# A change to a kernel

A Trainium2 kernel in raw Bass. Each change is traced through the code before it is run; then its result is given, and at the end why.

## The inputs

From the reference program:

~~~python
kernel_name = 'mk_adaln_d1_jaxref_r8_3d2d8e'
~~~

The reference program's inputs, by name, type and shape:

~~~text
L0_attn_input_states: float32 [4, 512, 256]
L0_attn_mask: int32 [1, 1, 256]
L0_attn_W_in: float32 [8512, 256]
L0_attn_conv_w: float32 [4352, 4]
L0_attn_conv_b: float32 [4352]
L0_attn_dt_bias: float32 [64]
L0_attn_A_log: float32 [64]
L0_attn_D: float32 [64]
L0_attn_norm_w: float32 [4096]
L0_attn_W_out: float32 [256, 4096]
L0_ffn_gate_w: float32 [64, 256]
L0_ffn_experts_w1: float32 [64, 176, 256]
L0_ffn_experts_w2: float32 [64, 256, 176]
L0_ffn_shared_gate_up: float32 [704, 256]
L0_ffn_shared_down: float32 [256, 352]
L0_c: float32 [4, 256]
L0_wmod: float32 [256, 1536]
~~~

## The kernel

This version passes the check below. Parts that the changes do not touch are left out, as marked.

~~~python
from contextlib import ExitStack
import numpy as np
import concourse.bass as bass
from concourse import mybir
P = 128
F32 = mybir.dt.float32
F32R = mybir.dt.float32r
U32 = mybir.dt.uint32
ALU = mybir.AluOpType
ACT = mybir.ActivationFunctionType
AX_X = mybir.AxisListType.X
BATCH, SEQ, EMB = 4, 512, 256
HEADS, HEAD_DIM, STATE, TAPS, CHUNK = 64, 64, 128, 4, 32
INTER = HEADS * HEAD_DIM
EXPERTS, EXP_INNER, TOP_K = 64, 176, 6
SHARED_INNER = 2 * EXP_INNER
EPS = 1e-5
TOKENS = BATCH * SEQ
KE = EMB // P
TILES = SEQ // P
PAIRS = INTER // P
CPT = P // CHUNK
SEG = HEADS * CHUNK
SEG_UNIT = 2 * SEQ
UNITS_PER_TILE = SEG // SEG_UNIT
HPU = SEG_UNIT // CHUNK
IN_COLS = 2 * KE * P
NW_AT, D_AT, TAP_AT = 0, 1, 2
SCALARS = TAP_AT + TAPS + 1
W1_COLS = KE * EXP_INNER
IHALF = EXP_INNER // 2
ECOLS = W1_COLS + 2 * EMB
HALVES = 2
BPH = BATCH // HALVES
SH_CHUNKS = -(-SHARED_INNER // P)
UNITS = SH_CHUNKS * BPH
GTILES = TOKENS // P
ETILES = (TOKENS * TOP_K) // P + EXPERTS
EROWS = ETILES * P
DEEP = 4
ZERO_COLS = EROWS * EMB // (BATCH * PAIRS // 2 * P)
TINY = -1.0
def constants():
    k = np.arange(P)
    same = (k[:, None] // CHUNK) == (k[None, :] // CHUNK)
    ident = np.eye(P)
    later = same & (k[:, None] > k[None, :])
    upto = (k[:, None] % CHUNK) <= np.arange(CHUNK)
    return np.concatenate([ident, later, same, upto, (upto - 1.0) * 1e30, np.ones((P, P))], 1).astype(np.float32)
def routing_constants():
    k = np.arange(P)
    return np.concatenate([k[:, None] < k[None, :], (k[:, None] <= k[None, :])[:, :EXPERTS],
                           np.tile(np.arange(ETILES), (P, 1)), np.tile(np.arange(GTILES) * P, (P, 1))], 1).astype(np.float32)
def program(nc, x_t, in_w, out_w, scalars, bc_w, bc_conv, dt_w, dt_bias, a_log, c_t, mod_w, gate_w, shared_w,
            shared_d, expert_w, const, route_const, grouped, outputs, out_t):
    ctx = ExitStack()
    with ctx:
        def sem(name):
            return ctx.enter_context(nc.semaphore(name))
        START = {"wi_lo": 2, "wo_lo": 2, "gate": 2, "y_done": 2, "out_mm": 2, "y_sq": 2, "y_hi": 2, "attn_res": 1,
# ... lines 61 to 65 left out
        def sb(name, shape, dt=F32, on=ctx):
            return on.enter_context(nc.sbuf_tensor(name, shape, dt))
        CONSTS = 4 * P + 2 * CHUNK
# ... lines 69 to 97 left out
        RC = P + EXPERTS + ETILES + GTILES
        rconst = sb("rconst", [P, RC])
        before, upto_e = rconst[:, 0:P], rconst[:, P:P + EXPERTS]
        tile_no = rconst[:, P + EXPERTS:P + EXPERTS + ETILES]
        steps_of_p = rconst[:, P + EXPERTS + ETILES:RC]
        zeros_out = sb("zeros_out", [P, ZERO_COLS])
        with ExitStack() as part:
# ... lines 105 to 127 left out
        with ExitStack() as part:
# ... lines 129 to 155 left out
            last_of = sb("last_of", [P, 1], on=part)
            passed = sb("passed", [P, ETILES], on=part)
            owner_no = sb("owner_no", [P, ETILES], U32, on=part)
            pos = sb("pos", [P, GTILES, EXPERTS], on=part)
            key = sb("key", [P, GTILES, EXPERTS], on=part)
# ... lines 161 to 203 left out
        bank = [ctx.enter_context(nc.psum_tensor(f"bank{i}", [P, SEQ], F32)) for i in range(8)]
# ... lines 205 to 210 left out
        S = {}
# ... lines 212 to 226 left out
        def tile_pair(a, n, h):
            return a[bass.ds((DEEP * n + 2 * h) * P, 2 * P), :].rearrange("(t p) n -> p t n", p=P)
        def modcol(which, k, b):
            return mod[:, which * KE + k, bass.ds(b, 1)]
        grouped_rows = grouped.rearrange("(r n) -> r n", n=EMB)
        SETUP = 17 * 16
        @block.sync
        def _(sp):
            for dst, src in ((consts[:, :], const), (cvec[:, :, :], c_t), (modw[:, :, :], mod_w),
                             (scal[:, :, :], scalars), (bcw[:, :, :, :], bc_w), (bcc[:, :, :], bc_conv),
                             (dtw[:, :, :], dt_w), (dtb[:, :], dt_bias),
                             (alog[:, :], a_log.partition_broadcast(P)), (gatew[:, :, :], gate_w),
                             (rconst[:, :], route_const), (shw[:, :, :], shared_w), (shd[:, :, :], shared_d)):
                sp.dma_start(dst, src).then_inc(S["setup"], 16)
            for b in range(BATCH):
                x = slice(b * SEQ, (b + 1) * SEQ)
                sp.dma_start(x_all[:, :, x], x_t[:, :, x]).then_inc(S["setup"], 16)
            sp.wait_ge(S["zeros_set"], 1)
            with sp.Fori(0, BATCH) as b:
                with sp.Fori(0, PAIRS // 2) as jj:
                    sp.dma_start(grouped.rearrange("(c p n) -> c p n", p=P, n=ZERO_COLS)
                                 [bass.ds(b * (PAIRS // 2) + jj, 1), :, :].rearrange("a p n -> p (a n)"), zeros_out[:, :])\
                        .then_inc(S["xs_zero"], 16)
                    for par in range(2):
                        g = b * PAIRS + 2 * jj + par
                        sp.wait_ge(S["wi_lo"], START["wi_lo"] + g - 1)
                        sp.dma_start(wi[:, par, :], in_w[bass.ds(2 * jj + par, 1), :, :].rearrange("a p n -> p (a n)"))\
                            .then_inc(S[f"wi{par}"], 16)
                        sp.wait_ge(S["wo_lo"], START["wo_lo"] + g - 1)
                        sp.dma_start(wo[:, par, :], out_w[bass.ds(2 * jj + par, 1), :, :].rearrange("a p n -> p (a n)"))\
                            .then_inc(S[f"wo{par}"], 16)
            def load(n, h):
                i_ = DEEP * n + 2 * h
                owners = [sp.value_load(owner_no[0:1, bass.ds(i_ + c, 1)], min_val=0, max_val=EXPERTS - 1) for c in range(2)]
                for c, e in enumerate(owners):
                    sp.wait_ge(S["w_lo"], START["w_lo"] + i_ + c - 3)
                    sp.wait_ge(S["w2_lo"], START["w2_lo"] + i_ + c - 3)
                    sp.dma_start(ew[:, 2 * h + c, :], expert_w[bass.ds(e, 1), :, :].rearrange("a p n -> p (a n)"))\
                        .then_inc(S[f"w_in{2 * h + c}"], 16)
            def store(n, h):
                sp.wait_ge(S["row_done"], START["row_done"] + DEEP * n + 2 * h + 2)
                sp.dma_start(tile_pair(outputs, n, h), y_rows[:, 2 * h:2 * h + 2, :]).then_inc(S[f"row_out{h}"], 16)
            sp.wait_ge(S["owners"], 1)
            for n in range(2):
                for h in range(2):
                    load(n, h)
            with sp.Fori(1, ETILES // DEEP - 1) as n:
                for h in range(2):
                    store(n - 1, h)
                    load(n + 1, h)
            for n in (ETILES // DEEP - 2, ETILES // DEEP - 1):
                for h in range(2):
                    store(n, h)
            for b in range(BATCH):
                sp.wait_ge(S["final"], START["final"] + (b + 1) * TILES * KE)
                sp.dma_start(out_t[:, :, b * SEQ:(b + 1) * SEQ], x_all[:, :, b * SEQ:(b + 1) * SEQ]).then_inc(S["stored"], 16)
            sp.wait_ge(S["stored"], 16 * BATCH)
        @block.tensor
        def _(pe):
            mm = nc.tensor.matmul
            def split_mm(out, w_hi, w_lo, x_hi, x_lo, first, last):
                mm(out, w_hi, x_hi, start=first, stop=False)
                mm(out, w_hi, x_lo, start=False, stop=False)
                return mm(out, w_lo, x_hi, start=False, stop=last)
            def norm(phase):
                def mean(b):
                    r = phase * BATCH + b
                    if r >= 2:
                        pe.wait_ge(S["centred"], (r - 1) * KE)
                    for k in range(KE):
                        i = mm(p_mean[r % 2][:, :], ones, x_all[:, k, b * SEQ:(b + 1) * SEQ], start=k == 0, stop=k == KE - 1)
                    i.then_inc(S["mean"], 1)
                mean(0)
                for b in range(BATCH):
# ... lines 301 to 308 left out
                    i.then_inc(S["variance"], 1)
            def slot(b, j, par, do_in=True, do_mid=True, do_out="mid"):
                g = b * PAIRS + j
                x = bass.ds(b * SEQ, SEQ)
# ... lines 313 to 360 left out
            with pe.Fori(0, BATCH) as b:
# ... lines 362 to 375 left out
                for t in range(TILES):
                    i = mm(p_out[0][:, t * P:(t + 1) * P], bcf[:, 0, t * P:(t + 1) * P], bcf[:, 1, t * P:(t + 1) * P],
                           start=True, stop=True)
                i.then_inc(S["g_mm"], 1)
                with pe.Fori(0, TILES) as t:
                    for n in range(UNITS_PER_TILE):
                        r = (b * TILES + t) * UNITS_PER_TILE + n
                        pe.wait_ge(S["mov_lo"], r + 1)
                        for c in range(2):
# ... lines 385 to 387 left out
                            heads = bass.ds(t * HEADS + n * HPU + c * (HPU // 2), HPU // 2)
                            mm(bank[4 * n + c][:, :], later_r, hi, start=True, stop=False)
                            mm(bank[4 * n + c][:, :], later_r, lo, start=False, stop=False)
                            mm(bank[4 * n + c][:, :], ident_r, mask_r[:, None, :].broadcast_to([P, HPU // 2, CHUNK]),
                               start=False, stop=True).then_inc(S["seg_mm"], 1)
                            mm(bank[4 * n + 2 + c][:, :], same_r, hi, start=True, stop=False)
                            mm(bank[4 * n + 2 + c][:, :], same_r, lo, start=False, stop=False)
                            for part_ in (at_hi, at_lo):
# ... lines 396 to 410 left out
                pe.wait_ge(S["ssq_done"], START["ssq_done"] + (b + 1) * PAIRS)
                mm(p_hid[:, :], ones, ssq[:, :], start=True, stop=True).then_inc(S["ssq_mm"], 1)
            pe.wait_ge(S["attn_res"], START["attn_res"] + BATCH * KE)
            norm(1)
            for b in range(BATCH):
# ... lines 416 to 426 left out
                for t in range(TILES):
                    x = slice(b * SEQ + t * P, b * SEQ + (t + 1) * P)
                    for k in range(KE):
                        o = bank[5 + t // 2][:, (t % 2) * EMB + k * P:(t % 2) * EMB + (k + 1) * P]
                        mm(o, h_hi[:, k, x], ident_r, start=True, stop=False)
                        i = mm(o, h_lo[:, k, x], ident_r, start=False, stop=True)
                i.then_inc(S["h_turned"], 1)
            pe.wait_ge(S["taken"], BATCH)
# ... lines 435 to 437 left out
            for g in range(GTILES):
                o = p_rank[g // 8][:, (g % 8) * EXPERTS:(g % 8 + 1) * EXPERTS]
                i = mm(o, before_r[:, :], taken_r[:, g, :], start=True, stop=g == 0)
                for c in range(g):
                    i = mm(o, ones_r[:, :], taken_r[:, c, :], start=False, stop=c == g - 1)
            i.then_inc(S["rank_mm"], 1)
            pe.wait_ge(S["tiles_done"], 1)
            mm(p_offset[:, 0:EXPERTS], tiles_row[0:EXPERTS, :], before[0:EXPERTS, 0:EXPERTS], start=True, stop=True)
            mm(p_offset[0:EXPERTS, EXPERTS:EXPERTS + 8], upto_e[0:EXPERTS, :], tiles_row[0:EXPERTS, 0:8],
               start=True, stop=True).then_inc(S["offset_mm"], 1)
            pe.wait_ge(S["passed"], 1)
            mm(p_owner[:, 0:ETILES], ones[0:EXPERTS, :], passed[0:EXPERTS, :], start=True, stop=True)\
                .then_inc(S["owner_mm"], 1)
            pe.wait_ge(S["setup_lo"], 5)
            pe.wait_ge(S["h_copied"], BATCH)
            pe.wait_ge(S["owners"], 1)
            def down(u, w_hi, w_lo, rows, q, first=False, last=False):
                hi, lo = hw_hi[0:rows, q, :], hw_lo[0:rows, q, :]
                pe.wait_ge(S["hw_hi"], START["hw_hi"] + u + 1)
                for k in range(KE):
                    w = slice(k * P, (k + 1) * P)
                    mm(p_moe[q * KE + k][:, :], w_hi[0:rows, w], hi, start=first, stop=False)
                    mm(p_moe[q * KE + k][:, :], w_lo[0:rows, w], hi, start=False, stop=False)
                pe.wait_ge(S["weighted"], START["weighted"] + u + 1)
                for k in range(KE):
                    i = mm(p_moe[q * KE + k][:, :], w_hi[0:rows, k * P:(k + 1) * P], lo, start=False, stop=last)
                i.then_inc(S["expert_mm"], 1)
            with pe.Fori(0, HALVES) as hf:
                base = hf * UNITS
                pe.wait_ge(S["result"], START["result"] + hf * BPH * KE)
                def shared_rows(n):
                    return min(P, SHARED_INNER - n * P)
                def inner_shared(u):
                    n, q = divmod(u, BPH)
                    rows = shared_rows(n)
                    pe.wait_ge(S["weighted"], START["weighted"] + base + u - 1)
                    x = bass.ds((hf * BPH + q) * SEQ, SEQ)
                    for p, at_ in ((p_inner[q], 0), (p_comb[q], SHARED_INNER)):
                        for k in range(KE):
                            w = slice(at_ + n * P, at_ + n * P + rows)
                            i = split_mm(p[0:rows, :], shw_hi[:, k, w], shw_lo[:, k, w], h_hi[:, k, x], h_lo[:, k, x],
                                         k == 0, k == KE - 1)
                    i.then_inc(S["inner"], 1)
                def down_shared(u):
                    n, q = divmod(u, BPH)
                    down(base + u, shd_hi[:, n, :], shd_lo[:, n, :], shared_rows(n), q, first=n == 0, last=n == SH_CHUNKS - 1)
                SU = SH_CHUNKS * BPH
# ... lines 485 to 487 left out
                        down_shared(u - 1)
                down_shared(SU - 1)
            def turn(n, r):
                i_ = DEEP * n + r
                pe.wait_ge(S[f"x_in{r // 2}"], 16 * n + 16)
                pe.wait_ge(S["x_lo"], START["x_lo"] + i_ - 1)
                for k in range(KE):
                    i = nc.tensor.transpose(p_x[r % 2][:, k * P:(k + 1) * P], x_rows[:, r, k * P:(k + 1) * P], ident)
                i.then_inc(S["x_turned"], 1)
            def first(n, r):
                i_ = DEEP * n + r
                pe.wait_ge(S["w_lo"], START["w_lo"] + i_ + 1)
                pe.wait_ge(S["hid_silu"], START["hid_silu"] + i_ - 1)
                pe.wait_ge(S["x_lo"], START["x_lo"] + i_ + 1)
                for a in range(2):
                    for k in range(KE):
                        w = slice(k * EXP_INNER + a * IHALF, k * EXP_INNER + (a + 1) * IHALF)
                        x = slice(k * P, (k + 1) * P)
                        i = split_mm(p_first[r % 2][0:IHALF, a * P:(a + 1) * P], ew_hi[:, r, w], ew_lo[:, r, w],
                                     xe_hi[:, r, x], xe_lo[:, r, x], k == 0, k == KE - 1)
                i.then_inc(S["first_mm"], 1)
            def second(n, r):
                i_ = DEEP * n + r
                pe.wait_ge(S["row_done"], START["row_done"] + i_ - 1)
                pe.wait_ge(S["w2_lo"], START["w2_lo"] + i_ + 1)
                pe.wait_ge(S["hid_lo"], START["hid_lo"] + i_ + 1)
                for a in range(2):
                    w = slice(W1_COLS + a * EMB, W1_COLS + (a + 1) * EMB)
                    x = slice(a * P, (a + 1) * P)
                    i = split_mm(p_row[r % 2][:, 0:EMB], hid_hi[0:IHALF, r % 2, x], hid_lo[0:IHALF, r % 2, x],
                                 ew_hi[0:IHALF, r, w], ew_lo[0:IHALF, r, w], a == 0, a == 1)
                i.then_inc(S["second_mm"], 1)
            def step(n, r, before_it=True, ahead=True):
                if ahead:
                    turn(n + (r + 2) // DEEP, (r + 2) % DEEP)
                first(n, r)
                if before_it:
                    second(n - 1 if r == 0 else n, (r - 1) % DEEP)
            pe.wait_ge(S["result"], START["result"] + BATCH * KE)
            pe.wait_ge(S["weighted"], START["weighted"] + HALVES * UNITS)
            turn(0, 0)
            turn(0, 1)
            for r in range(DEEP):
                step(0, r, before_it=r > 0)
            with pe.Fori(1, ETILES // DEEP - 1) as n:
                for r in range(DEEP):
                    step(n, r)
            for r in range(DEEP):
                step(ETILES // DEEP - 1, r, ahead=r < DEEP - 2)
            second(ETILES // DEEP - 1, DEEP - 1)
            with pe.Fori(0, BATCH) as b:
                for t in range(TILES):
                    g = b * TILES + t
                    pe.wait_ge(S["final"], START["final"] + KE * (g - 1))
                    pe.wait_ge(S["acc_chain"], START["acc_chain"] + TOP_K * (g + 1))
                    for k in range(KE):
                        i = nc.tensor.transpose(p_x[t % 2][:, k * P:(k + 1) * P], acc_rows[:, t % 2, k * P:(k + 1) * P], ident)
                    i.then_inc(S["acc_turned"], 1)
        @block.scalar
        def _(act):
            f = nc.scalar.activation
            def high(dst, src):
                return f(dst, src, ACT.Identity)
            act.wait_ge(S["setup"], SETUP)
            f(cact[:, :, :], cvec[:, :, :], ACT.Silu).then_inc(S["silu_c"], 1)
            f(consts_r[:, :], consts[:, 0:3 * P + 2 * CHUNK], ACT.Identity).then_inc(S["consts_cast"], 1)
            for dst, src in ((dtw_hi, dtw), (bcw_hi, bcw), (gatew_hi, gatew)):
                high(dst[:], src[:]).then_inc(S["setup_hi"], 1)
            f(aexp[:, :], alog[:, :], ACT.Exp).then_inc(S["aneg_exp"], 1)
            def norm(phase):
                def square(b):
                    r = phase * BATCH + b
                    act.wait_ge(S["centred"], (r + 1) * KE)
                    if r >= 2:
                        act.wait_ge(S["variance"], r - 1)
                    f(xsq[:, r % 2], xc[:, r % 2], ACT.Square).then_inc(S["squared"], 1)
                square(0)
                for b in range(BATCH):
                    r = phase * BATCH + b
                    if b + 1 < BATCH:
                        square(b + 1)
                    act.wait_ge(S["var_eps"], r + 1)
                    if r >= 2:
                        act.wait_ge(S["rstd_done"], r - 1)
                    f(std[:, r % 2, :], var[:, r % 2, :], ACT.Sqrt).then_inc(S["std_done"], 1)
                    act.wait_ge(S["xhat"], r + 1)
                    if r >= 2:
                        act.wait_ge(S["normed_lo"], (r - 1) * KE)
                    for k in range(KE):
                        f(h[:, r % 2, k, :], xc[:, r % 2, k, :], ACT.Identity, bias=mod[:, 3 * phase * KE + k, b:b + 1],
                          scale=mod[:, (3 * phase + 1) * KE + k, b:b + 1]).then_inc(S["normed"], 1)
                        act.wait_ge(S["normed"], r * KE + k + 1)
                        high(h_hi[:, k, b * SEQ:(b + 1) * SEQ], h[:, r % 2, k, :]).then_inc(S["normed_hi"], 1)
            def take_in(b, j, par):
                g = b * PAIRS + j
                act.wait_ge(S[f"wi{par}"], 8 * (g - par) + 16)
                act.wait_ge(S["gate"], START["gate"] + g - 1)
                high(wi_hi[:, par, :], wi[:, par, :]).then_inc(S["wi_hi"], 1)
            def slot(b, j, par, do_in=True, next_in=True, take_out=True, finish=True):
                g = b * PAIRS + j
                if finish:
                    act.wait_ge(S["y_done"], START["y_done"] + g - 1)
                    act.wait_ge(S["out_mm"], START["out_mm"] + g - 3)
                    f(y_hi[:, par, :], y[:, par, :], ACT.Identity, scale=scal[:, bass.ds(j - 2, 1), NW_AT:NW_AT + 1]
                      .rearrange("p a n -> p (a n)")).then_inc(S["y_hi"], 1)
                    act.wait_ge(S["ssq_done"], START["ssq_done"] + g - 2)
                    f(ysq[:, :], y[:, par, :], ACT.Square).then_inc(S["y_sq"], 1)
                if do_in:
                    def col(at_):
                        return scal[:, bass.ds(j, 1), at_:at_ + 1].rearrange("p a n -> p (a n)")
                    act.wait_ge(S["hid"], g + 1)
                    f(acc[:, par, :], p_hid[:, :], ACT.Identity, bias=col(TAP_AT + TAPS),
                      scale=col(TAP_AT + TAPS - 1)).then_inc(S["tap0"], 1)
                if next_in:
                    take_in(b, j + 1, 1 - par)
                if do_in:
                    act.wait_ge(S["gate"], START["gate"] + g + 1)
                    f(gs[:, par, :], p_gate[:, :], ACT.Silu).then_inc(S["silu_g"], 1)
                    act.wait_ge(S["taps"], START["taps"] + (TAPS - 1) * (g + 1))
                    f(xf[:, par, :], acc[:, par, :], ACT.Silu).then_inc(S["silu_x"], 1)
                if take_out:
                    q = 1 - par
                    act.wait_ge(S[f"wo{q}"], 8 * (g - 1 - q) + 16)
                    act.wait_ge(S["out_mm"], START["out_mm"] + g - 2)
                    high(wo_hi[:, q, :], wo[:, q, :]).then_inc(S["wo_hi"], 1)
            act.wait_ge(S["mod_chain"], 10)
            norm(0)
            with act.Fori(0, BATCH) as b:
                act.wait_ge(S["z_done"], 2 * b + 2)
                f(zexp[:, :], zabs[:, :], ACT.Exp, scale=-1.0).then_inc(S["dt_exp"], 1)
                act.wait_ge(S["dt_exp"], b + 1)
                f(zln[:, :], zexp[:, :], ACT.Ln, bias=1.0).then_inc(S["dt_ln"], 1)
                for n, p in enumerate((p_hid, p_gate)):
                    act.wait_ge(S["bc_mm"], 2 * b + n + 1)
                    f(bcacc[:, n, :], p[:, :], ACT.Identity, bias=bcc[:, n, TAPS:TAPS + 1],
                      scale=bcc[:, n, TAPS - 1:TAPS]).then_inc(S["bc_tap0"], 1)
                act.wait_ge(S["at_done"], b + 1)
                high(at_hi[:, :, :], at[:, :, :]).then_inc(S["at_split_hi"], 1)
                act.wait_ge(S["bc_taps"], 2 * (TAPS - 1) * (b + 1))
                for n in range(2):
                    f(bcf[:, n, :], bcacc[:, n, :], ACT.Silu).then_inc(S["bc_silu"], 1)
                with act.Fori(0, TILES) as t:
                    for n in range(UNITS_PER_TILE):
                        r = (b * TILES + t) * UNITS_PER_TILE + n
                        act.wait_ge(S["seg_done"], START["seg_done"] + r - 1)
                        for c in range(2):
                            act.wait_ge(S["seg_mm"], START["seg_mm"] + 4 * r + 2 * c + 2)
                            f(e1[:, n, c * SEQ:(c + 1) * SEQ], bank[4 * n + c][:, :], ACT.Exp).then_inc(S["seg_exp"], 1)
                            f(e2[:, n, c * SEQ:(c + 1) * SEQ], bank[4 * n + 2 + c][:, :], ACT.Exp).then_inc(S["seg_exp"], 1)
                take_in(b, 0, 0)
                act.wait_ge(S["seg_done"], START["seg_done"] + (b + 1) * TILES * UNITS_PER_TILE)
                slot(b, 0, 0, take_out=False, finish=False)
                slot(b, 1, 1, finish=False)
                with act.Fori(1, PAIRS // 2 - 1) as jj:
                    slot(b, 2 * jj, 0)
                    slot(b, 2 * jj + 1, 1)
                slot(b, PAIRS - 2, 0)
                slot(b, PAIRS - 1, 1, next_in=False)
                slot(b, PAIRS, 0, do_in=False, next_in=False)
                slot(b, PAIRS + 1, 1, do_in=False, next_in=False, take_out=False)
                act.wait_ge(S["ssq_var"], b + 1)
                f(rms, ms, ACT.Sqrt).then_inc(S["ssq_std"], 1)
            act.wait_ge(S["attn_res"], START["attn_res"] + BATCH * KE)
            norm(1)
            act.wait_ge(S["setup_raw"], 3)
            f(before_r[:, :], before, ACT.Identity)
            f(ones_r[:, :], ones, ACT.Identity).then_inc(S["setup_hi"], 1)
            for dst, src in ((shw_hi, shw), (shd_hi, shd)):
                high(dst[:], src[:]).then_inc(S["setup_hi"], 1)
            for b in range(BATCH):
                act.wait_ge(S["lsub_done"], b + 1)
                f(lexp[:, :, :], lsub[:, :, :], ACT.Exp).then_inc(S["lexp_done"], 1)
                act.wait_ge(S["h_turned"], b + 1)
                for n in range(2):
                    i = f(ht[:, b * TILES + 2 * n:b * TILES + 2 * n + 2, :], bank[5 + n][:, :].rearrange("p (t n) -> p t n", t=2),
                          ACT.Identity)
                i.then_inc(S["h_copied"], 1)
            def unit(u, q, rows=P):
                act.wait_ge(S["inner"], u + 1)
                act.wait_ge(S["weighted"], START["weighted"] + u - 1)
                f(hs[0:rows, q, :], p_inner[q][0:rows, :], ACT.Silu).then_inc(S["inner_silu"], 1)
                act.wait_ge(S["prod"], u + 1)
                act.wait_ge(S["expert_mm"], START["expert_mm"] + u - 1)
                high(hw_hi[0:rows, q, :], hw[0:rows, q, :]).then_inc(S["hw_hi"], 1)
            with act.Fori(0, HALVES) as hf:
                for u in range(UNITS):
                    unit(hf * UNITS + u, u % BPH, min(P, SHARED_INNER - u // BPH * P))
            def weights(n, r):
                i_ = DEEP * n + r
                act.wait_ge(S[f"w_in{r}"], 16 * n + 16)
                act.wait_ge(S["second_mm"], START["second_mm"] + i_ - 3)
                high(ew_hi[:, r, :], ew[:, r, :]).then_inc(S["w_hi"], 1)
            def load_rows(n, h):
                act.wait_ge(S["x_turned"], START["x_turned"] + DEEP * n + 2 * h - 2)
                act.dma_start(x_rows[:, 2 * h:2 * h + 2, :], tile_pair(grouped_rows, n, h)).then_inc(S[f"x_in{h}"], 16)
            def rows_in(n, r):
                i_ = DEEP * n + r
                act.wait_ge(S["x_turned"], START["x_turned"] + i_ + 1)
                act.wait_ge(S["first_mm"], START["first_mm"] + i_ - 3)
                high(xe_hi[:, r, :], p_x[r % 2][:, 0:EMB]).then_inc(S["x_hi"], 1)
            def step(n, r, ahead=True, more=True):
                i_ = DEEP * n + r
                if more and r % 2 == 0:
                    load_rows(n + 1, r // 2)
                if ahead:
                    weights(n + (r + 2) // DEEP, (r + 2) % DEEP)
                    rows_in(n + (r + 2) // DEEP, (r + 2) % DEEP)
                act.wait_ge(S["hid_lo"], START["hid_lo"] + i_ - 1)
                act.wait_ge(S["first_mm"], START["first_mm"] + i_ + 1)
                f(hid[0:IHALF, r % 2, :], p_first[r % 2][0:IHALF, 0:2 * P], ACT.Silu).then_inc(S["hid_silu"], 1)
                act.wait_ge(S["second_mm"], START["second_mm"] + i_ - 1)
                act.wait_ge(S["hid_silu"], START["hid_silu"] + i_ + 1)
                high(hid_hi[0:IHALF, r % 2, :], hid[0:IHALF, r % 2, :]).then_inc(S["hid_hi"], 1)
            act.wait_ge(S["sent0"], 8 * GTILES * TOP_K)
            act.wait_ge(S["sent1"], 8 * GTILES * TOP_K)
            load_rows(0, 0)
            load_rows(0, 1)
            weights(0, 0)
            weights(0, 1)
            rows_in(0, 0)
            rows_in(0, 1)
            with act.Fori(0, ETILES // DEEP - 1) as n:
                for r in range(DEEP):
                    step(n, r)
            for r in range(DEEP):
                step(ETILES // DEEP - 1, r, ahead=r < DEEP - 2, more=False)
        @block.vector
        def _(dve):
            v = nc.vector
            def low(dst, src, hi):
                return v.tensor_tensor(dst, src, hi.bitcast(F32), ALU.subtract)
            for n, (name, credit) in enumerate(START.items()):
                v.memset(start[:, n:n + 1], 0.0).then_inc(S[name], credit)
            v.memset(zeros_out[:, :], 0.0).then_inc(S["zeros_set"], 1)
            dve.wait_ge(S["setup"], SETUP)
            dve.wait_ge(S["setup_hi"], 3)
            for dst, src, hi in ((dtw_lo, dtw, dtw_hi), (bcw_lo, bcw, bcw_hi), (gatew_lo, gatew, gatew_hi)):
                low(dst[:], src[:], hi[:]).then_inc(S["setup_lo"], 1)
            dve.wait_ge(S["mod_mm"], 1)
            v.tensor_copy(mod[:, :, :], p_out[0][:, 0:6 * KE * BATCH].rearrange("p (n b) -> p n b", b=BATCH))\
                .then_inc(S["mod_chain"], 1)
            dve.wait_ge(S["mod_chain"], 1)
            dve.wait_ge(S["aneg_exp"], 1)
            v.tensor_scalar(aneg[:, :], aexp[:, :], -1.0, None, ALU.mult).then_inc(S["aneg_done"], 1)
            for n in (1, 4):
                c = mod[:, n * KE:(n + 1) * KE, :]
                v.tensor_scalar(c, c, 1.0, None, ALU.add)
            for n, w in enumerate((2, 5)):
                g = mod[:, w * KE:(w + 1) * KE, :]
                v.tensor_scalar(gneg[:, n], g, -1.0, None, ALU.mult)
                v.tensor_scalar(gsign[:, n], g, 0.0, 2.0, ALU.is_ge, ALU.mult).then_inc(S["mod_chain"], 1)
            dve.wait_ge(S["mod_chain"], 3)
            for n, w in enumerate((2, 5)):
                g = mod[:, w * KE:(w + 1) * KE, :]
                v.tensor_tensor(gmag[:, n], g, gneg[:, n], ALU.max).then_inc(S["mod_chain"], 1)
            dve.wait_ge(S["mod_chain"], 5)
            v.tensor_scalar(gmag[:, :], gmag[:, :], 0.25, None, ALU.max).then_inc(S["mod_chain"], 1)
            v.tensor_scalar(gsign[:, :], gsign[:, :], -1.0, None, ALU.add).then_inc(S["mod_chain"], 1)
            dve.wait_ge(S["mod_chain"], 7)
            for n, w in enumerate((2, 5)):
                v.tensor_tensor(mod[:, w * KE:(w + 1) * KE, :], gmag[:, n], gsign[:, n], ALU.mult)\
                    .then_inc(S["mod_chain"], 1)
            dve.wait_ge(S["mod_chain"], 9)
            v.memset(start[:, 0:1], 0.0).then_inc(S["mod_chain"], 1)
            def norm(phase):
                def centre(b):
                    r = phase * BATCH + b
                    dve.wait_ge(S["mean"], r + 1)
                    if r >= 2:
                        dve.wait_ge(S["normed"], (r - 1) * KE)
                        dve.wait_ge(S["squared"], r - 1)
                    for k in range(KE):
                        v.scalar_tensor_tensor(xc[:, r % 2, k, :], p_mean[r % 2][:, :], -1.0 / EMB,
                                               x_all[:, k, b * SEQ:(b + 1) * SEQ], ALU.mult, ALU.add)\
                            .then_inc(S["centred"], 1)
                centre(0)
                for b in range(BATCH):
                    r = phase * BATCH + b
                    if b + 1 < BATCH:
                        if b + 1 >= 2:
                            split(b - 1, phase)
                        centre(b + 1)
                    dve.wait_ge(S["variance"], r + 1)
                    if r >= 2:
                        dve.wait_ge(S["std_done"], r - 1)
                    v.tensor_scalar(var[:, r % 2, :], p_var[r % 2][:, :], 1.0 / EMB, EPS, ALU.mult, ALU.add)\
                        .then_inc(S["var_eps"], 1)
                    dve.wait_ge(S["std_done"], r + 1)
                    v.reciprocal(rstd[:, r % 2, :], std[:, r % 2, :]).then_inc(S["rstd_done"], 1)
                    dve.wait_ge(S["rstd_done"], r + 1)
                    dve.wait_ge(S["squared"], r + 1)
                    v.tensor_tensor(xc[:, r % 2], xc[:, r % 2], rstd[:, r % 2, None, :].broadcast_to([P, KE, SEQ]),
                                    ALU.mult).then_inc(S["xhat"], 1)
                for b in (BATCH - 2, BATCH - 1):
                    split(b, phase)
            def split(b, phase):
                r = phase * BATCH + b
                dve.wait_ge(S["normed_hi"], (r + 1) * KE)
                for k in range(KE):
                    x = slice(b * SEQ, (b + 1) * SEQ)
                    low(h_lo[:, k, x], h[:, r % 2, k, :], h_hi[:, k, x]).then_inc(S["normed_lo"], 1)
            def conv(dst, src, taps, done, base):
                for d in range(1, TAPS):
                    if d > 1:
                        dve.wait_ge(S[done], START.get(done, 0) + base + d - 1)
                    v.scalar_tensor_tensor(dst[:, d:], src[:, 0:SEQ - d], taps(TAPS - 1 - d), dst[:, d:],
                                           ALU.mult, ALU.add).then_inc(S[done], 1)
            def moving(b, t, n):
                r = (b * TILES + t) * UNITS_PER_TILE + n
                dve.wait_ge(S["seg_mm"], START["seg_mm"] + 4 * (r - 1))
                a = at[:, :, :].rearrange("p t h -> p (t h)")[:, bass.ds(t * HEADS + n * HPU, HPU)]
                v.tensor_tensor(mov_hi[:, n, :].rearrange("p (h l) -> p h l", l=CHUNK),
                                a[:, :, None].broadcast_to([P, HPU, CHUNK]),
                                upto[:, None, :].broadcast_to([P, HPU, CHUNK]), ALU.mult).then_inc(S["mov_hi"], 1)
            def segments(b, t, n):
                r = (b * TILES + t) * UNITS_PER_TILE + n
                dve.wait_ge(S["seg_exp"], START["seg_exp"] + 4 * (r + 1))
                J = PAIRS // UNITS_PER_TILE
                out = el[:, n * J:(n + 1) * J, bass.ds(t, 1), :, :].rearrange("p j a h l -> p j (a h l)")
                v.tensor_tensor(out, e1[:, n, :].rearrange("p (j n) -> p j n", j=J),
                                e2[:, n, :].rearrange("p (j n) -> p j n", j=J), ALU.add).then_inc(S["seg_done"], 1)
            def slot(b, j, par, do_in=True, do_mid=True, finish=True):
                g = b * PAIRS + j
                q = 1 - par
                def col(pair, at_):
                    return scal[:, bass.ds(pair, 1), at_:at_ + 1].rearrange("p a n -> p (a n)")
                if do_mid:
                    dve.wait_ge(S["ssm"], START["ssm"] + g - 1)
                    e = el[:, bass.ds(j - 1, 1), :, :, :].rearrange("p a t h l -> p (a t h) l")
                    v.tensor_tensor(m[:, :, :, :].rearrange("p t h (r l) -> p (t h) r l", l=CHUNK),
                                    e[:, :, None, :].broadcast_to([P, TILES * 2, CPT, CHUNK]),
                                    gmask[:, :, :, :].rearrange("p t h (r l) -> p (t h) r l", l=CHUNK), ALU.mult)\
                        .then_inc(S["m_done"], 1)
                    dve.wait_ge(S["turned"], g)
                    d = dt[:, :, bass.ds(2 * (j - 1), 2)]
                    v.tensor_tensor(xt[:, :, :].rearrange("p t (a n) -> p t a n", a=3)[:, :, 0:3:2, :],
                                    p_turn[:, :].rearrange("p (t a n) -> p t a n", t=TILES, a=2),
                                    d[:, :, :, None].broadcast_to([P, TILES, 2, HEAD_DIM]), ALU.mult)\
                        .then_inc(S["xt_done"], 1)
                if finish:
                    dve.wait_ge(S["y_hi"], START["y_hi"] + g - 1)
                    dve.wait_ge(S["out_mm"], START["out_mm"] + g - 3)
                    v.scalar_tensor_tensor(y_lo[:, par, :], y[:, par, :], col(j - 2, NW_AT), y_hi[:, par, :].bitcast(F32),
                                           ALU.mult, ALU.subtract).then_inc(S["y_lo"], 1)
                if do_in:
                    dve.wait_ge(S["tap0"], g + 1)
                    conv(acc[:, par, :], p_hid, lambda n: col(j, TAP_AT + n), "taps", (TAPS - 1) * g)
                if do_mid:
                    dve.wait_ge(S["ssm"], START["ssm"] + g)
                    v.scalar_tensor_tensor(yt[:, :], xf[:, q, :], col(j - 1, D_AT), p_y[:, :], ALU.mult, ALU.add)\
                        .then_inc(S["y_skip"], 1)
                    dve.wait_ge(S["y_skip"], START["y_skip"] + g)
                    dve.wait_ge(S["y_sq"], START["y_sq"] + g - 2)
                    v.tensor_tensor(y[:, q, :], yt[:, :], gs[:, q, :], ALU.mult).then_inc(S["y_done"], 1)
            norm(0)
            v.memset(xt[:, :, :], 0.0).then_inc(S["aneg_done"], 1)
            with dve.Fori(0, BATCH) as b:
                dve.wait_ge(S["dt_mm"], b + 1)
                v.tensor_scalar(z[:, :], p_turn[:, :], dtb[:, 0:1], None, ALU.add).then_inc(S["z_done"], 1)
                dve.wait_ge(S["z_done"], 2 * b + 1)
                v.scalar_tensor_tensor(zabs[:, :], z[:, :], -1.0, z[:, :], ALU.mult, ALU.max).then_inc(S["z_done"], 1)
                dve.wait_ge(S["dt_ln"], b + 1)
                v.scalar_tensor_tensor(dt_head[:, :], z[:, :], 0.0, zln[:, :], ALU.max, ALU.add)\
                    .then_inc(S["dt_plus"], 1)
                for n, p in enumerate((p_hid, p_gate)):
                    dve.wait_ge(S["bc_tap0"], 2 * b + n + 1)
                    conv(bcacc[:, n, :], p, lambda i, n=n: bcc[:, n, i:i + 1], "bc_taps", (TAPS - 1) * (2 * b + n))
                dve.wait_ge(S["dt_turned"], b + 1)
                v.tensor_copy(dt[:, :, :], p_y[:, :].rearrange("p (t h) -> p t h", t=TILES)[:, :, 0:HEADS])\
                    .then_inc(S["dt_done"], 1)
                dve.wait_ge(S["dt_done"], b + 1)
                v.tensor_tensor(at[:, :, :], dt[:, :, :], aneg[:, None, :].broadcast_to([P, TILES, HEADS]), ALU.mult)\
                    .then_inc(S["at_done"], 1)
                dve.wait_ge(S["at_split_hi"], b + 1)
                low(at_lo[:, :, :], at[:, :, :], at_hi[:, :, :]).then_inc(S["at_split_lo"], 1)
                dve.wait_ge(S["g_mm"], b + 1)
                for hd in range(2):
                    v.tensor_tensor(gmask[:, :, hd, :], p_out[0][:, :].rearrange("p (t l) -> p t l", t=TILES),
                                    same[:, None, :].broadcast_to([P, TILES, P]), ALU.mult).then_inc(S["g_done"], 1)
                moving(b, 0, 0)
                moving(b, 0, 1)
                with dve.Fori(0, TILES - 1) as t:
                    for n in range(UNITS_PER_TILE):
                        moving(b, t + 1, n)
                        segments(b, t, n)
                segments(b, TILES - 1, 0)
                segments(b, TILES - 1, 1)
                dve.wait_ge(S["seg_done"], START["seg_done"] + (b + 1) * TILES * UNITS_PER_TILE)
                slot(b, 0, 0, do_mid=False, finish=False)
                slot(b, 1, 1, finish=False)
                with dve.Fori(1, PAIRS // 2) as jj:
                    slot(b, 2 * jj, 0)
                    slot(b, 2 * jj + 1, 1)
                slot(b, PAIRS, 0, do_in=False)
                slot(b, PAIRS + 1, 1, do_in=False, do_mid=False)
                dve.wait_ge(S["ssq_mm"], START["ssq_mm"] + b + 1)
                v.tensor_scalar(ms, p_hid[:, :], 1.0 / INTER, EPS, ALU.mult, ALU.add).then_inc(S["ssq_var"], 1)
                dve.wait_ge(S["ssq_std"], b + 1)
                v.reciprocal(rinv, rms).then_inc(S["ssq_inv"], 1)
                dve.wait_ge(S["ssq_inv"], b + 1)
                dve.wait_ge(S["out_mm"], START["out_mm"] + (b + 1) * PAIRS)
                for k in range(KE):
                    v.tensor_tensor(attn[:, k, :], p_out[k][:, :], rinv, ALU.mult)\
                        .then_inc(S["attn_scaled"], 1)
                dve.wait_ge(S["attn_scaled"], (b + 1) * KE)
                for k in range(KE):
                    xs = x_all[:, k, bass.ds(b * SEQ, SEQ)]
                    v.scalar_tensor_tensor(xs, attn[:, k, :], modcol(2, k, b), xs, ALU.mult, ALU.add)\
                        .then_inc(S["attn_res"], 1)
            dve.wait_ge(S["attn_res"], START["attn_res"] + BATCH * KE)
            norm(1)
            v.memset(no[:, :], 0).then_inc(S["setup_raw"], 3)
            dve.wait_ge(S["setup_hi"], 6)
            for dst, src, hi in ((shw_lo, shw, shw_hi), (shd_lo, shd, shd_hi)):
                low(dst[:], src[:], hi[:]).then_inc(S["setup_lo"], 1)
            chain = [0]
            def step(i):
                i.then_inc(S["router_chain"], 1)
                chain[0] = chain[0] + 1
                dve.wait_ge(S["router_chain"], chain[0])
            def wide(a):
                return a[:, :, None].broadcast_to([P, TILES, EXPERTS])
            for b in range(BATCH):
                dve.wait_ge(S["logit"], b + 1)
                logits = bank[4][:, 0:TILES * EXPERTS].rearrange("p (t e) -> p t e", t=TILES)
                step(v.tensor_reduce(lmax[:, :], logits, AX_X, ALU.max))
                v.tensor_tensor(lsub[:, :, :], logits, wide(lmax), ALU.subtract).then_inc(S["lsub_done"], 1)
                dve.wait_ge(S["lexp_done"], b + 1)
                step(v.tensor_reduce(lsum[:, :], lexp[:, :, :], AX_X, ALU.add))
                step(v.reciprocal(lrec[:, :], lsum[:, :]))
                step(v.tensor_tensor(prob[:, :, :], lexp[:, :, :], wide(lrec), ALU.mult))
                for t in range(TILES):
                    i = v.max(top8[:, t, :], prob[:, t, :])
                step(i)
                step(v.memset(top8[:, :, TOP_K:], TINY))
                for t in range(TILES):
                    i = v.match_replace(rest[:, t, :], top8[:, t, :], prob[:, t, :], TINY)
                step(i)
                step(v.scalar_tensor_tensor(kept[:, :, :], rest[:, :, :], 0.0, prob[:, :, :], ALU.max, ALU.subtract))
                step(v.tensor_reduce(ksum[:, :], kept[:, :, :], AX_X, ALU.add))
                step(v.reciprocal(krec[:, :], ksum[:, :]))
                v.tensor_tensor(shares[:, b * TILES:(b + 1) * TILES, :], kept[:, :, :], wide(krec), ALU.mult)
                mask = taken_r[:, b * TILES:(b + 1) * TILES, :]
                v.tensor_scalar(mask, rest[:, :, :], 0.0, None, ALU.is_lt).then_inc(S["taken"], 1)
            route = [0]
            def link(i):
                i.then_inc(S["route_chain"], 1)
                route[0] = route[0] + 1
                dve.wait_ge(S["route_chain"], route[0])
# ... lines 937 to 957 left out
            dve.wait_ge(S["owner_mm"], 1)
            v.tensor_scalar(owner_no[:, :], p_owner[:, 0:ETILES], float(EXPERTS - 1), None, ALU.min).then_inc(S["owners"], 1)
            def unit(u, q, rows=P):
                dve.wait_ge(S["inner_silu"], u + 1)
                dve.wait_ge(S["hw_hi"], START["hw_hi"] + u - 1)
                v.tensor_tensor(hw[0:rows, q, :], hs[0:rows, q, :], p_comb[q][0:rows, :], ALU.mult)\
                    .then_inc(S["prod"], 1)
                dve.wait_ge(S["hw_hi"], START["hw_hi"] + u + 1)
                dve.wait_ge(S["expert_mm"], START["expert_mm"] + u - 1)
                low(hw_lo[0:rows, q, :], hw[0:rows, q, :], hw_hi[0:rows, q, :]).then_inc(S["weighted"], 1)
# ... lines 968 to 986 left out
            def rows_in(n, r):
                dve.wait_ge(S["x_hi"], DEEP * n + r + 1)
                low(xe_lo[:, r, :], p_x[r % 2][:, 0:EMB], xe_hi[:, r, :]).then_inc(S["x_lo"], 1)
            def second_weights(n, r):
                dve.wait_ge(S["w_hi"], DEEP * n + r + 1)
                w = slice(W1_COLS, ECOLS)
                low(ew_lo[:, r, w], ew[:, r, w], ew_hi[:, r, w]).then_inc(S["w2_lo"], 1)
            def row_out(n, r):
                i_ = DEEP * n + r
                dve.wait_ge(S["second_mm"], START["second_mm"] + i_ + 1)
                dve.wait_ge(S[f"row_out{r // 2}"], START["row_out0"] + 16 * n)
                v.tensor_copy(y_rows[:, r, :], p_row[r % 2][:, 0:EMB]).then_inc(S["row_done"], 1)
            def step(n, r, before_it=True, ahead=True, ahead2=True):
                if ahead2:
                    rows_in(n + (r + 2) // DEEP, (r + 2) % DEEP)
                dve.wait_ge(S["hid_hi"], DEEP * n + r + 1)
                low(hid_lo[0:IHALF, r % 2, :], hid[0:IHALF, r % 2, :], hid_hi[0:IHALF, r % 2, :]).then_inc(S["hid_lo"], 1)
                if ahead:
                    second_weights(n + (r + 1) // DEEP, (r + 1) % DEEP)
                if before_it:
                    row_out(n - 1 if r == 0 else n, (r - 1) % DEEP)
# ... lines 1008 to 1010 left out
            for r in range(DEEP):
                step(0, r, before_it=r > 0)
            with dve.Fori(1, ETILES // DEEP - 1) as n:
                for r in range(DEEP):
                    step(n, r)
            for r in range(DEEP):
                step(ETILES // DEEP - 1, r, ahead=r < DEEP - 1, ahead2=r < DEEP - 2)
            row_out(ETILES // DEEP - 1, DEEP - 1)
            dve.wait_ge(S["share_chain"], 3 * TOP_K)
            with dve.Fori(0, BATCH) as b:
# ... lines 1021 to 1039 left out
        def _(pool):
            g_ = nc.gpsimd
            def low(dst, src, hi):
                return g_.tensor_tensor(dst, src, hi.bitcast(F32), ALU.subtract)
            def take_in(b, j, par):
                g = b * PAIRS + j
                pool.wait_ge(S["wi_hi"], g + 1)
                low(wi_lo[:, par, :], wi[:, par, :], wi_hi[:, par, :]).then_inc(S["wi_lo"], 1)
            def slot(b, j, par, next_in=True, take_out=True, finish=True):
                g = b * PAIRS + j
                if finish:
                    pool.wait_ge(S["y_sq"], START["y_sq"] + g - 1)
                    pool.wait_ge(S["ssq_done"], START["ssq_done"] + g - 2)
                    pool.wait_ge(S["ssq_zero"], b + 1)
                    g_.tensor_tensor(ssq[:, :], ssq[:, :], ysq[:, :], ALU.add).then_inc(S["ssq_done"], 1)
                if next_in:
                    take_in(b, j + 1, 1 - par)
                if take_out:
                    pool.wait_ge(S["wo_hi"], g)
                    low(wo_lo[:, 1 - par, :], wo[:, 1 - par, :], wo_hi[:, 1 - par, :]).then_inc(S["wo_lo"], 1)
# ... lines 1060 to 1088 left out
            def pass_by():
                return g_.tensor_tensor(passing[:, :], no[:, 0:1], no[:, 0:1], ALU.add)
            def row_numbers(g, par):
                g_.tensor_tensor(row_at[:, par, :], rows6[:, :, :].rearrange("p t k -> p (t k)")[:, bass.ds(g * TOP_K, TOP_K)],
                                 no[:, 0:TOP_K], ALU.add).then_inc(S["row_at"], 1)
# ... lines 1094 to 1096 left out
            def send(g, use, par):
                if use is not None:
                    pool.wait_ge(S[f"sent{par}"], 16 * TOP_K * use)
                h_tile = ht[:, :, :].rearrange("p t n -> p (t n)")[:, bass.ds(g * EMB, EMB)]
                g_.tensor_tensor(h_send[:, par, :].rearrange("p (k n) -> p k n", k=KE), h_tile.rearrange("p (k n) -> p k n", k=KE),
                                 ones[:, None, :].broadcast_to([P, KE, P]), ALU.mult).then_inc(S["row_at"], 1)
                row_numbers(g, par)
                pool.wait_ge(S["row_at"], 3 * g + 2)
                pass_by().then_inc(S["row_at"], 1)
                for k in range(TOP_K):
                    g_.indirect_dma_start(grouped_rows, bass.IndirectOffsetOnAxis(row_at[:, par, k:k + 1], 0),
                                          h_send[:, par, :], None).then_inc(S[f"sent{par}"], 16)
            send(0, None, 0)
            send(1, None, 1)
            with pool.Fori(1, GTILES // 2) as n:
                send(2 * n, n, 0)
                send(2 * n + 1, n, 1)
            with pool.Fori(0, ETILES // DEEP) as n:
                for r in range(DEEP):
                    pool.wait_ge(S["w_hi"], DEEP * n + r + 1)
                    w = slice(0, W1_COLS)
                    low(ew_lo[:, r, w], ew[:, r, w], ew_hi[:, r, w]).then_inc(S["w_lo"], 1)
            pool.wait_ge(S["row_out0"], START["row_out0"] + 16 * ETILES // DEEP)
            pool.wait_ge(S["row_out1"], START["row_out1"] + 16 * ETILES // DEEP)
            with pool.Fori(0, BATCH) as b:
                for t in range(TILES):
# ... lines 1123 to 1131 left out
def kernel(L0_attn_input_states, L0_attn_mask, L0_attn_W_in, L0_attn_conv_w, L0_attn_conv_b, L0_attn_dt_bias,
# ... lines 1133 to 1136 left out
    def rows(a):
        return a.reshape(-1, P, a.shape[1]).transpose(1, 0, 2)
# ... lines 1139 to 1173 left out
    args = [nc.dram_tensor(n, a.shape, F32, kind="ExternalInput").ap() for n, a in arrays.items()]
    out = nc.dram_tensor("out_t", (P, KE, TOKENS), F32, kind="ExternalOutput").ap()
    grouped = nc.dram_tensor("grouped", (EROWS * EMB,), F32).ap()
    outputs = nc.dram_tensor("outputs", (EROWS, EMB), F32).ap()
# ... lines 1178 to 1181 left out
~~~

## The check

Each version is built for the chip and then run in the instruction-level simulator with its race detector on. The run must end, and the outputs must be finite and agree with the reference within bounds. A version can fail by a data race, a semaphore race, a deadlock, NaN or inf, wrong values, a read of memory that it has not written, or a refusal by the build. The simulator fills memory that was never written with NaN and refuses most reads of bytes that still belong to an earlier tile.

## Change 1, to the kernel above

~~~diff
--- before.py
+++ after.py
@@ -685,12 +685,12 @@
                 act.wait_ge(S["x_turned"], START["x_turned"] + i_ + 1)
                 act.wait_ge(S["first_mm"], START["first_mm"] + i_ - 3)
                 high(xe_hi[:, r, :], p_x[r % 2][:, 0:EMB]).then_inc(S["x_hi"], 1)
-            def step(n, r, ahead=True, more=True):
+            def step(n, r, ahead1=True, ahead=True, more=True):
                 i_ = DEEP * n + r
                 if more and r % 2 == 0:
                     load_rows(n + 1, r // 2)
-                if ahead:
-                    weights(n + (r + 2) // DEEP, (r + 2) % DEEP)
+                if ahead1:
+                    weights(n + (r + 1) // DEEP, (r + 1) % DEEP)
                     rows_in(n + (r + 2) // DEEP, (r + 2) % DEEP)
                 act.wait_ge(S["hid_lo"], START["hid_lo"] + i_ - 1)
                 act.wait_ge(S["first_mm"], START["first_mm"] + i_ + 1)
@@ -703,14 +703,13 @@
             load_rows(0, 0)
             load_rows(0, 1)
             weights(0, 0)
-            weights(0, 1)
             rows_in(0, 0)
             rows_in(0, 1)
             with act.Fori(0, ETILES // DEEP - 1) as n:
                 for r in range(DEEP):
                     step(n, r)
             for r in range(DEEP):
-                step(ETILES // DEEP - 1, r, ahead=r < DEEP - 2, more=False)
+                step(ETILES // DEEP - 1, r, ahead1=r < DEEP - 1, ahead=r < DEEP - 2, more=False)
         @block.vector
         def _(dve):
             v = nc.vector
~~~

### Trace

1. The diff, in order.
   - Hunk 1 gives the scalar engine's `step` a new parameter `ahead1`. It replaces `if ahead:` with `if ahead1:` and moves `weights` from tile i+2 to tile i+1. The unchanged `rows_in(n + (r + 2) // DEEP, ...)` now sits under `ahead1`. Touched: `ew_hi`, `w_hi`, `xe_hi`, `x_hi`, `x_turned`.
   - Hunk 2 drops `weights(0, 1)` from the prologue, and the tail call passes `ahead1=r < DEEP - 1, ahead=r < DEEP - 2`.
   - The lines for DVE's prologue here, and START's credits, are partly left out.

2. Sizes: ETILES = 2048*6/128 + 64 = 160, so there are 40 groups of four and tiles i = 0..159. The scalar loop runs n = 0..38, and the tail is n = 39.

3. Is every tile's weight still cast once and in order? The prologue casts tile 0 and step i casts i+1. Step(0,0) casts 1, step(0,3) casts (1,0), step(38,3) casts (39,0), and the tail steps r = 0, 1, 2 cast (39,1), (39,2), (39,3). That is 160 casts in order, so `w_in{r}` at 16n+16 and the `w_hi` counts stay matched.

4. Can `ew_hi` be overwritten too early? Casting tile i+1 fills the slot of tile i-3 and waits `second_mm >= START + (i+1) - 3` = START + i-2, which means second(0..i-3) completed. Before that, `first(i-3)` and `second(i-3)` waited for `w_lo` and `w2_lo` of that tile, so the Pool and DVE reads of the slot are finished too. The moved write is ordered.

5. Could the later cast make a cycle?
   - At a middle tile i = 20, the cast of 21 is in scalar step 20 and waits second_mm of START + 18. PE issues second(17) in its step 18, which needs nothing from scalar step 20.
   - PE `first(21)` waits `w_lo` START + 22, fed by Pool from `w_hi` 22, which step 20 has posted.
   - DVE step 20 calls `second_weights` for 21 and waits `w_hi` 22, again posted in scalar step 20.
   - For SP, `load(n+1, 1)` with c=1 waits `w_lo` START + 4n+4. This needs cast 4n+3, made in scalar step 4n+2, while the data of `load(n+1, 0)` is first needed in step 4n+3. `store(n-1, 1)` needs row_done 4n only. No cycle arises here.

6. Does the start still work? The prologue does weights(0,0), rows_in(0,0) and rows_in(0,1). PE does turn 0 and 1, then step(0,0): turn 2, `first(0)` with `w_lo` START + 1. Scalar step 0 casts tile 1, takes rows 2 (`x_turned` START + 3, posted by turn 2), then waits first_mm START + 1. This proceeds.

7. What does the new guard do to `rows_in` in the tail? Before, it ran only for r = 0, 1, as rows (39,2) and (39,3). Now r = 2 runs too. `n + (r + 2) // DEEP` = 39 + 1 = 40 and `(r + 2) % DEEP` = 0, so the call is `rows_in(40, 0)` with i_ = 160.

8. That call executes `act.wait_ge(S["x_turned"], START["x_turned"] + i_ + 1)`, so it needs START + 161. PE's supply comes from `i.then_inc(S["x_turned"], 1)` in `turn`. There are two prologue turns, one each for steps 0..155 (groups 0 to 38), and two in the tail, since `ahead=r < DEEP - 2` there. That gives 2 + 156 + 2 = 160. The final transposes post `acc_turned` instead. The credit is added on both sides, so its value does not matter. The count stops at START + 160, one short.

9. Does anything skip the wait? The parameter `ahead` is passed but no printed line of the scalar `step` reads it any more, so nothing does. The scalar stream stops in step(39,2) before its Silu for tile 158. `hid_hi` 159 is never posted, DVE waits for it in its step(39,2), `hid_lo` 159 never comes, and PE stops in `second(39, 2)`. Then `row_done` stays short, SP's last `store` waits, and Pool's wait on `row_out1` does not pass.

10. Weighing: the moved cast is ordered by `second_mm` and causes no race. The extra `rows_in(40, 0)` waits for a 161st turn that no printed line makes, on every schedule, and nothing wrong is written before it. The forecast is a hang near the end of the expert phase.

Verdict before the run: it deadlocks (chance of passing: 2 in 100).

### Result

The version deadlocked.

~~~text
DeadlockException: Deadlock detected!
simulate(): machine quiescent with 19 timeline(s) still parked — deadlock:
  The program has branches, so an instruction said to be still to come may never run.
  Core 0: ACT is stuck at I-2644 (EventSemaphore, just before kernel.py:550): x_turned (Sem211) is 164 and must be >= 165. Everything found on this core that adds to it has run; DVE I-2682 (Memset, kernel.py:719) is the last in program order.
  Core 0: PL is stuck at I-4419 (EventSemaphore, just after kernel.py:1042): row_out0 (Sem226) is 640 and must be >= 656. SP I-388 (DMACopy, kerne
~~~

## Trying a fix

Steps 7 and 8 found this fault. ACT's `x_turned` stands at 164, credit 4 plus 160 turns, while `rows_in(40, 0)` asks for 165. `rows_in` needs its own guard back, `ahead`, which the tail still passes; `ahead1` fits only `weights`.

~~~diff
--- before.py
+++ after.py
@@ -692,4 +692,5 @@
                 if ahead1:
                     weights(n + (r + 1) // DEEP, (r + 1) % DEEP)
+                if ahead:
                     rows_in(n + (r + 2) // DEEP, (r + 2) % DEEP)
                 act.wait_ge(S["hid_lo"], START["hid_lo"] + i_ - 1)
~~~

In the tail `rows_in` now runs only for r = 0 and 1, so its largest demand is START + 160, which PE supplies. `weights` still runs for r = 0, 1, 2 and makes 160 casts. The later cast keeps its wait on `second_mm`, and the failing run had already carried it to the tail. The remaining risk is a fault in the last tiles or the final phase, whose lines are partly left out; it seems small. Chance of passing: 95 in 100.

The patched version passed the check.

The run confirms that the tail's guard was the whole fault: the run now ends and the outputs agree. The patched version was not run on a chip. The patch cures the fault: the wait without a supply is gone, and no order is added. It gives up nothing, since `weights` stays one tile ahead in the prologue, the loop and the tail. The credit of 4 is set on a left-out line: it is what the message's 164 leaves after 160 turns, and the shortfall of one does not depend on it.

## Why change 1 failed

The deciding rule comes from the code: a wait passes only when the increments of its semaphore add up to its threshold, so a look-ahead call must not wait for more increments than its producer makes. Before the change one guard, `ahead=r < DEEP - 2`, governed both `weights` and `rows_in` at two tiles ahead, and PE's tail ended its `turn` calls at the same r. A chip runs the same instructions and would hang as well; not run.

The trace in hindsight. The forecast was right. Steps 7 and 8 decided it, and the message confirms the shortfall of one.

Step 9 is false in its last sentence where it says "SP's last `store` waits", and inexact where it names Pool's wait on `row_out1`. SP already stops at `store(39, 0)`, which needs `row_done` at START + 158 while 157 rows are done. Pool stops one line earlier, on `row_out0`, and does not reach `row_out1`.

The patched version settles the moved cast of steps 4 and 5 in the simulator, as it keeps `weights` at tile i+1.

To carry over. When a look-ahead call is regrouped under a new guard, evaluate each guarded call's tile index in the peeled last group, and compare its wait with the number of increments the producer makes. A guard parameter that is still passed but no longer read is one sign to look for.
